# A change to a kernel

A Trainium2 kernel in raw Bass. Each change is traced through the code before it is run; then its result is given, and at the end why.

## The inputs

The reference program's inputs, by name, type and shape:

~~~text
x: float32 [8, 128, 128]
cond_1024: float32 [8, 128]
fside_Bx1x1024x16_0: float32 [8, 1, 128, 16]
L0_cond_router_W: float32 [256, 8]
L0_cond_router_bias: float32 [8]
L0_cond_w1: float32 [128, 256]
L0_cond_w3: float32 [128, 256]
L0_cond_w2: float32 [256, 128]
L0_cond_W1e: float32 [8, 128, 128]
L0_cond_W2e: float32 [8, 128, 128]
L0_ffn_router_w: float32 [8, 128]
L0_ffn_w1: float32 [128, 1536]
L0_ffn_w2: float32 [1536, 128]
L1_cond_W_z: float32 [128, 128]
L1_cond_U_z: float32 [128, 128]
L1_cond_C_z: float32 [128, 128]
L1_cond_b_z: float32 [128]
L1_cond_W_r: float32 [128, 128]
L1_cond_U_r: float32 [128, 128]
L1_cond_C_r: float32 [128, 128]
L1_cond_b_r: float32 [128]
L1_cond_W: float32 [128, 128]
L1_cond_U: float32 [128, 128]
L1_cond_C: float32 [128, 128]
L1_cond_b: float32 [128]
L1_ffn_W1: float32 [8, 128, 512]
L1_ffn_b1: float32 [8, 512]
L1_ffn_W2: float32 [8, 512, 128]
L1_ffn_b2: float32 [8, 128]
L1_ffn_gate_w: float32 [128, 8]
L1_ffn_gate_b: float32 [8]
L1_ffn_temperature: float32 []
L2_cond_W: float32 [128, 128]
L2_cond_fc_bias: float32 [128]
L2_ffn_gate_w: float32 [128, 8]
L2_ffn_gate_b: float32 [8]
L2_ffn_w1: float32 [8, 128, 512]
L2_ffn_b1: float32 [8, 512]
L2_ffn_w2: float32 [8, 512, 128]
L2_ffn_b2: float32 [8, 128]
L3_cond_Wx: float32 [128, 128]
L3_cond_Wh: float32 [128, 128]
L3_cond_b: float32 [128]
L3_ffn_P_w: float32 [64, 128]
L3_ffn_U1: float32 [12, 64]
L3_ffn_U2: float32 [12, 64]
L3_ffn_U3: float32 [12, 64]
L3_ffn_W1: float32 [12, 512, 128]
L3_ffn_W2: float32 [12, 128, 512]
L3_ffn_b2: float32 [12, 128]
~~~

## The kernel

This version passes the check below. Parts that the changes do not touch are left out, as marked.

~~~python
from contextlib import ExitStack
import concourse.bass as bass
from concourse import mybir
F32 = mybir.dt.float32
F32R = mybir.dt.float32r
ALU = mybir.AluOpType
ACT = mybir.ActivationFunctionType
AX = mybir.AxisListType
P = 128
B, T, D = 8, 128, 128
CT = 32
CHUNKS = T // CT
N = CT * B
TILES = N // P
E = 8
E3 = 12
NR3 = 3
F = 512
Q = F // P
R = 16
DA = 64
# ... lines 22 to 41 stand in the diff
    UNITS += layer_units("B", k, 0, LU - HOLD if k < CHUNKS - 1 else LU)
SLOTS = len(UNITS) + 2
AT = {u: n for n, u in enumerate(UNITS)}
# ... lines 45 to 51 stand in the diff
    return u[0] in "CF" and u[:2] != ("C", 0) or u[0] in "AB" and u[1] % 2 == 1
DOWNS = [n for n, u in enumerate(UNITS) if fills_y(u)]
# ... lines 54 to 62 stand in the diff
def x_early(n):
    stream, i, k = unit(n)
    return [("logits0", k)] if (stream, i) == ("A", 0) else [("logits1", k)] if (stream, i) == ("B", 0) else []
def x_mid(n):
    names = [(name, unit(n - lag)[2]) for name, lag, place in (
# ... lines 68 to 88 left out
def at(start, n):
    return slice(start, start + n)
def made_by_act(n):
    return sum(stream in "FAB" or stream == "C" and i > 1 for stream, i, c in UNITS[:n + 1])
class OwnOrder:
    def __init__(self, engine, sem):
        self.engine, self.sem, self.n = engine, sem, 0
# ... lines 96 to 99 left out
def adaln_ffn_program(nc, a, out):
    with ExitStack() as ctx:
        def sb(name, shape, dtype=F32, scope=ctx):
            return scope.enter_context(nc.sbuf_tensor(name, shape, dtype))
# ... lines 104 to 107 left out
        def sem(name):
            return ctx.enter_context(nc.semaphore(name))
        ident = sb("ident", [P, P])
# ... lines 111 to 128 left out
        inv_temp = sb("inv_temp", [P, 1])
# ... lines 130 to 136 left out
        xT = h3[:, B:]
# ... lines 138 to 143 left out
        c0 = (l2_in, sb("c0_odd", [P, N]))
        l1_x, l2_x = parts("l1_x", [P, N]), parts("l2_x", [P, N])
        gated = sb("gated", [P, 4, 512])
        acc_a = sb("acc_a", [P, TILES, D])
        acc_b = sb("acc_b", [P, TILES, D])
# ... lines 149 to 154 left out
        NG = TILES * NR3 * E3
        l3_cmp_a = sb("l3_cmp_a", [P, NG * E3])
        with ExitStack() as raw:
            stage = sb("stage", [P, E3 * F], scope=raw)
        l3_up_lo = sb("l3_up_lo", [P, E3, F], F32R)
        l3_up = (sb("l3_up_hi", [P, E3, F], F32R), l3_up_lo)
# ... lines 161 to 179 left out
        with ExitStack() as early:
            l0_up = sb("l0_up", [P, E, P], scope=early)
            l0_dn = sb("l0_dn", [P, E, D], scope=early)
            l0_w13 = sb("l0_w13", [P, 2, 2 * P], scope=early)
# ... lines 184 to 188 left out
            l0f_up = sb("l0f_up", [P, 12 * P], scope=early)
# ... lines 190 to 205 left out
        up, dn = ((l1_up_hi, l1_up_lo), (l2_up_hi, l2_up_lo)), (l1_dn, l2_dn)
        weighted = gated[:, 2:4, :]
        score = sb("score", [P, NG])
        sig_a = sb("sig_a", [P, NG])
# ... lines 210 to 214 left out
        gap = sb("gap", [P, NG])
        table = sb("table", [P, 1])
        comb = sb("comb", [P, NG])
# ... lines 218 to 223 stand in the diff
        okay = sb("okay", [P, E])
        combT_a = sb("combT_a", [P, N])
        combT_b = sb("combT_b", [P, N])
        pair_w = sb("pair_w", [P, 4 * D], F32R)
        U = [psum("U0"), psum("U1")]
        Y = [psum("Y0"), psum("Y1")]
# ... lines 230 to 232 left out
        consts = sem("consts")
        ld_first, ld_l0f = sem("ld_first"), sem("ld_l0f")
        ld_x, ld_small, ld_l0, ld_gru = sem("ld_x"), sem("ld_small"), sem("ld_l0"), sem("ld_gru")
        ld_l1, ld_l2, ld_w1, ld_w2 = sem("ld_l1"), sem("ld_l2"), sem("ld_w1"), sem("ld_w2")
        u_full, u_free = sem("u_full"), sem("u_free")
        y_full, y_free = sem("y_full"), sem("y_free")
        m_full, m_free = sem("m_full"), sem("m_free")
# ... lines 240 to 251 stand in the diff
        scaled_hi, scaled_all = sem("scaled_hi"), sem("scaled_all")
        l3_hid_hi, l3_hid_all = sem("l3_hid_hi"), sem("l3_hid_all")
        relu_done = sem("relu_done")
        rnn_pre, rnn_h = sem("rnn_pre"), sem("rnn_h")
        l3_consts, l3_ready, out_done = sem("l3_consts"), sem("l3_ready"), sem("out_done")
        dve_own, pool_own = sem("dve_own"), sem("pool_own")
# ... lines 258 to 299 left out
        def _(sp):
# ... lines 301 to 327 left out
        def _(pool):
# ... lines 329 to 380 left out
        def _(sc):
# ... lines 382 to 389 left out
            def gru_gates_of(step):
                sc.wait_ge(gru_zr, 2 * step + 1)
                nc.scalar.activation(zr_s[:, 1, :], HH[:, at(step % CT * B, B)], ACT.Tanh, scale=0.5).then_inc(gru_gates, 1)
                sc.wait_ge(gru_zr, 2 * step + 2)
                nc.scalar.activation(zr_s[:, 0, :], ZR[:, at(step % CT * B, B)], ACT.Tanh, scale=0.5).then_inc(gru_gates, 1)
            def gru_cand_of(step):
                sc.wait_ge(gru_hh, step + 1)
                nc.scalar.activation(cand[:, :], HH[:, at(N + step % CT * B, B)], ACT.Tanh).then_inc(gru_cand, 1)
# ... lines 398 to 401 left out
            def hidden(n):
# ... lines 403 to 405 left out
                sc.wait_ge(u_full, U_X + n + 1)
                if (stream, i) == ("C", 0):
                    nc.scalar.activation(act[:, :], U[n % 2][:, :], ACT.Tanh, scale=0.5).then_inc(e_full, 1)
                elif stream == "C":
# ... lines 410 to 417 stand in the diff
                        last = nc.scalar.activation(gated[:, n % 4, h * N:(h + 1) * N], U[n % 2][:, h * N:(h + 1) * N],
                                                    ACT.Gelu, bias=b1T[:, col:col + 1])
                    last.then_inc(ga_full, 1)
            def square_l0(n):
                stream, i, k = unit(n)
                if stream == "F":
                    sc.wait_ge(relu_done, k * 6 + i + 1)
                    nc.scalar.activation(gated[:, n % 4, :], relu[:, i % 2, :], ACT.Square).then_inc(ga_full, 1)
            def sigmoid_l0(n):
                if unit(n - 5)[:2] == ("C", 5):
                    sc.wait_ge(m_free, m_of("logits", unit(n - 5)[2]) + 1)
                    nc.scalar.activation(sig_a[:, 0:TILES * E], score[:, 0:TILES * E], ACT.Sigmoid).then_inc(l0_sig, 1)
            def softmax_tanh(count, n):
                sc.wait_ge(soft_gap, count)
# ... lines 432 to 438 left out
            def l2_input(n):
                if unit(n - 4)[:2] == ("A", LU - 1):
                    k = unit(n - 4)[2]
                    sc.wait_ge(pre_full, k + 1)
                    nc.scalar.activation(l2_in[:, :], bank_of("zp", k)[:, 0:N], ACT.Gelu).then_inc(l2_gelu, 1)
            def up_high(n):
                for l in range(2):
                    if n not in UP_HI_SLOTS[l]:
                        continue
                    e = UP_HI_SLOTS[l].index(n)
                    if e == 0:
                        sc.wait_ge((ld_l1, ld_l2)[l], 16 * L12_LOADS)
                        if l == 1:
                            sc.wait_ge(y_full, DOWNS.index(AT["C", 5, CHUNKS - 1]) + 1)
                    nc.scalar.activation(up[l][0][:, e, :], (l1_up_raw, l2_up_raw)[l][:, e, :], ACT.Copy).then_inc(up_hi, 1)
            def l3_high(n):
                if n in W1_SLOTS:
                    e = W1_SLOTS.index(n)
                    sc.wait_ge(m_full, m_of("up", e) + 1)
                    nc.scalar.activation(l3_up[0][:, e, :], bank_of("up", e)[:, :], ACT.Copy).then_inc(w1_hi, 1)
                if 0 <= n - W2_SLOT < E3:
                    e = n - W2_SLOT
# ... lines 461 to 488 stand in the diff
                                     ACT.Copy).then_inc(scaled_hi, 1)
            def idle(*_):
                pass
            def l3(c, step, route_next):
                for half in range(2):
# ... lines 494 to 497 left out
                    sc.wait_ge(u_full, U0_L3 + c * 2 + half + 1)
                    sc.wait_ge(y_full, Y0_L3 + c * Y_L3)
                    nc.scalar.activation(gated[:, half, :], U[half][:, :], ACT.Gelu).then_inc(l3_hid, 1)
                    sc.wait_ge(l3_hid, 2 * c + half + 1)
                    nc.scalar.activation(hid3[0][:, half, :], gated[:, half, :], ACT.Copy).then_inc(l3_hid_hi, 1)
# ... lines 503 to 509 left out
        def _(dve):
            own = OwnOrder(dve, dve_own)
            v = nc.vector
            def tt(out, in0, in1, op):
                return v.tensor_tensor(out=out, in0=in0, in1=in1, op=op)
            def ts(out, in0, s1, op0, s2=None, op1=None):
                if op1 is None:
                    return v.tensor_scalar(out, in0, s1, None, op0)
                return v.tensor_scalar(out, in0, s1, s2, op0, op1)
            def stt(out, in0, scalar, in1, op0, op1):
                return v.scalar_tensor_tensor(out=out, in0=in0, scalar=scalar, in1=in1, op0=op0, op1=op1)
# ... lines 521 to 524 left out
            def by_tile(bank):
                return bank[:, 0:TILES * D].rearrange("p (i d) -> p i d", i=TILES)
# ... lines 527 to 560 left out
            def gru_reset(step):
                h = h_of(step - 1)
                dve.wait_ge(gru_gates, 2 * step + 1)
                if step:
                    dve.wait_ge(gru_h, step)
                stt(rh[:, :], zr_s[:, 1, :], 1.0, h, ALU.add, ALU.mult).then_inc(gru_rh, 1)
                dve.wait_ge(gru_gates, 2 * step + 2)
                own(stt(zh[:, :], zr_s[:, 0, :], 1.0, h, ALU.add, ALU.mult))
                own(stt(keep[:, :], zh[:, :], -0.5, h, ALU.mult, ALU.add))
            def gru_update(step):
                dve.wait_ge(gru_cand, step + 1)
                own(stt(fresh[:, :], zr_s[:, 0, :], 1.0, cand[:, :], ALU.add, ALU.mult))
                stt(h_of(step), fresh[:, :], 0.5, keep[:, :], ALU.mult, ALU.add).then_inc(gru_h, 1)
            def split_l1(step):
                if step % CT not in (CT // 2 + 4, CT - 1):
                    return
                half = step % CT == CT - 1
                if half:
                    dve.wait_ge(gru_h, step + 1)
                src = h_gru[:, at(step // CT % 2 * N + half * (N // 2), N // 2)]
                cols = at(half * (N // 2), N // 2)
                own(v.tensor_copy(l1_x[0][:, cols], src))
                tt(l1_x[1][:, cols], src, l1_x[0][:, cols], ALU.subtract).then_inc(l1_split, 1)
# ... lines 584 to 600 left out
            tt(grp(score, GX, E), grp(M[1], GX, E), okay[:, :].unsqueeze(1).to_broadcast([P, GX, E]), ALU.add).then_inc(m_free, 1)
            def route_c():
                dve.wait_ge(l0_sig, 1)
                own(tt(grp(gap, GX, E), grp(sig_a, GX, E), bc[:, 0:E].unsqueeze(1).to_broadcast([P, GX, E]), ALU.add))
                top_mask(gap, GX, E, 2, (relu[:, 0, :], relu[:, 1, :]))
                own(tt(comb_x[:, :], sig_a[:, 0:SX], mask[:, 0:SX], ALU.mult))
                own(v.tensor_reduce(out=den[:, 0:GX], in_=grp(comb_x, GX, E), axis=AX.X, op=ALU.add))
                own(ts(okay[:, 0:GX], den[:, 0:GX], 1e-9, ALU.is_gt))
                own(ts(den[:, 0:GX], den[:, 0:GX], 1e-9, ALU.add))
                own(v.reciprocal(den[:, 0:GX], den[:, 0:GX]))
                own(tt(den[:, 0:GX], den[:, 0:GX], okay[:, 0:GX], ALU.mult))
                own(tt(grp(comb_x, GX, E), grp(comb_x, GX, E), over(den, GX, E), ALU.mult))
# ... lines 613 to 639 stand in the diff
                own(v.reciprocal(den[:, 0:TILES], den[:, 0:TILES]))
                own(tt(grp(comb_b, TILES, E), grp(comb_b, TILES, E), over(den, TILES, E), ALU.mult))
            PAIR = [((i * 2 + e2) * D, e2, i) for e2 in range(2) for i in range(TILES)]
            def finish(n):
                stream, i, k = unit(n)
                if (stream, i) == ("C", 0):
                    dve.wait_ge(e_full, k + 1)
                    stt(silu[:, :], act[:, :], 1.0, U[n % 2][:, :], ALU.add, ALU.mult).then_inc(silu_done, 1)
                if (stream, i) == ("C", 1):
# ... lines 649 to 677 stand in the diff
            def later_set_up():
                m = taken("mid", 0)
                v.tensor_copy(l2_uT[:, :], m[:, 0:P])
                v.tensor_copy(l2_wT[:, :], m[:, P:2 * P]).then_inc(m_free, 1)
                m = taken("mid", 1)
                tt(pair_bias[:, 0:3 * D], pair_bias[:, 0:3 * D], m[0:40, 0:3 * D], ALU.add).then_inc(m_free, 1)
                own(tt(pair_bias[:, 3 * D:], pair_bias[:, 3 * D:], cond_pair[:, :], ALU.add))
                dve.wait_ge(m_free, m_of("mid", 1) + 1)
# ... lines 686 to 691 left out
                v.tensor_copy(l3_uT[:, :], m[0:DA, 256:256 + NR3 * E3]).then_inc(m_free, 1)
                dve.wait_ge(ld_gru, 16 * GRU_LOADS)
                ts(gru_u[:, 2, :], gru_u[:, 2, :], 0.5, ALU.mult).then_inc(set_up, 1)
            def take_sums(n):
                if n == MID_SLOT + 1:
# ... lines 697 to 717 stand in the diff
                        e = UP_HI_SLOTS[l].index(n - 1)
                        dve.wait_ge(up_hi, l * E + e + 1)
                        tt(up[l][1][:, e, :], (l1_up_raw, l2_up_raw)[l][:, e, :], up[l][0][:, e, :],
                           ALU.subtract).then_inc(up_split, 1)
            def route_f(n):
                for back in (6, 7, 8):
                    stream, i, k = unit(n - back)
                    if (stream, i) == ("C", 5):
                        if back == 6:
                            f_router_compare(k + 1)
# ... lines 728 to 734 stand in the diff
                    j, e = DOWNS.index(n), i // 2
# ... lines 736 to 742 stand in the diff
                   bc[:, (1 + l) * E:(2 + l) * E].unsqueeze(1).to_broadcast([P, TILES, E]), ALU.add).then_inc(m_free, 1)
                dve.wait_ge(m_free, m_of(f"logits{l}", k) + 1)
                if l == 0:
                    own(ts(score[:, 0:S], score[:, 0:S], inv_temp[:, 0:1], ALU.mult))
                softmax_gaps(TILES, E)
            def layer_sums(n):
                stream, i, k = unit(n - 3)
                if (stream, i) == ("A", LU - 1):
                    x = x1[:, at(k * N, N)]
                    tt(x, x, taken("sum0", k)[:, 0:N], ALU.add).then_inc(m_free, 1)
                    tt(z1m[:, :].rearrange("p (t b) -> p t b", b=B), taken("zp", k)[:, N:].rearrange("p (t b) -> p t b", b=B),
                       rank_mask[:, 0:B].unsqueeze(1).to_broadcast([P, CT, B]), ALU.mult).then_inc(z_scaled, 1)
                if (stream, i) == ("B", LU - 1):
                    tt(x3[:, at(k * N, N)], x1[:, at(k * N, N)], taken("sum1", k)[:, 0:N], ALU.add).then_inc(m_free, 1)
# ... lines 757 to 804 left out
            def taken_late(n):
# ... lines 806 to 811 left out
                if 0 <= n - W2_SLOT < E3:
                    e = n - W2_SLOT
                    dve.wait_ge(w2_hi, e + 1)
                    hi, lo = [half[:, e, :, :].rearrange("p q d -> p (q d)") for half in l3_dn]
                    tt(lo, bank_of("down", e)[:, :], hi, ALU.subtract).then_inc(m_free, 1)
            def l3_first(n):
# ... lines 818 to 822 left out
                if n == L3_SCORE + 3:
                    l3_mask()
# ... lines 825 to 857 stand in the diff
                dve.wait_ge(b_full, c * (E3 // 2) + j + 1)
                bank = (HH, U[1])[j % 2]
                done = c * (E3 // 2) + j
                dve.wait_ge(scaled_all, done - 1 - E3 // 4)
                tt(weighted[:, j % 2, :].rearrange("p (e n) -> p e n", e=2), bank[:, :].rearrange("p (e n) -> p e n", e=2),
                   l3_in.unsqueeze(1).to_broadcast([P, 2, N]), ALU.mult).then_inc(b_free, 1)
# ... lines 864 to 867 left out
            def l3_scale_first(j):
# ... lines 869 to 872 left out
                tt(l3_weighted[:, j % 2, :].rearrange("p (e n) -> p e n", e=2), bank[:, :].rearrange("p (e n) -> p e n", e=2),
                   l3_in.unsqueeze(1).to_broadcast([P, 2, N]), ALU.mult).then_inc(b_free, 1)
# ... lines 875 to 884 left out
            def l3(c, route_next):
# ... lines 886 to 904 left out
                for i in range(TILES):
                    for g in range(E3 // 4):
                        j = i * (E3 // 4) + g
                        dve.wait_ge(y_full, y0 + j + 1)
                        for e4 in range(4):
                            e = 4 * g + e4
                            ins = stt(acc_a[:, i, :], Y[j % 2][:, e4 * D:(e4 + 1) * D], mix2[:, i, e:e + 1], acc_a[:, i, :],
# ... lines 912 to 922 left out
        def _(pe):
            def mm(out, lhsT, rhs, start=True, stop=True, shared=False):
                return nc.tensor.matmul(out, lhsT, rhs, start=start, stop=stop, skip_group_check=shared)
            def mm3(out, lhsT, rhs, first, last):
                mm(out, lhsT[0], rhs[0], first, False)
                mm(out, lhsT[1], rhs[0], False, False)
                return mm(out, lhsT[0], rhs[1], False, last)
# ... lines 930 to 956 left out
            def later_set_up():
                pe.wait_ge(ld_small, 16 * SMALL)
                m = bank("mid", 0)
                nc.tensor.transpose(m[:, 0:P], l2_v[:, :], ident[:, :])
                nc.tensor.transpose(m[:, P:2 * P], l2_w_in[:, :], ident[:, :]).then_inc(m_full, 1)
                m = bank("mid", 1)
                pe.wait_ge(set_up, 2)
                mm(m[0:40, 0:3 * D], cond_tok[:, 0:40], gru_c[:, :]).then_inc(m_full, 1)
                m = bank("mid", 2)
                mm(m[:, 0:2 * E * Q], b1_in[:, :], ident[0:2 * E * Q, 0:2 * E * Q])
                mm(m[:, 128:128 + DA], l3_p_in[:, :], ident[0:DA, 0:DA])
                mm(m[0:DA, 256:256 + NR3 * E3], l3_u_in[:, :], ident[0:NR3 * E3, 0:NR3 * E3]).then_inc(m_full, 1)
# ... lines 969 to 972 left out
            def gru_gates_of(step):
                if step == 0:
                    pe.wait_ge(set_up, 3)
                else:
                    pe.wait_ge(gru_h, step)
                if step % CT == 0:
                    pe.wait_ge(m_free, m_of("f", step // CT) + 1)
                    gru_inputs(step // CT)
                h = h_gru[:, at((step - 1) % (2 * CT) * B, B)]
                for g in (1, 0):
                    mm((ZR, HH)[g][:, at(step % CT * B, B)], gru_u[:, g, :], h, False, False, True).then_inc(gru_zr, 1)
            def gru_cand_of(step):
                pe.wait_ge(gru_rh, step + 1)
                mm(HH[:, at(N + step % CT * B, B)], gru_u[:, 2, :], rh[:, :], False, False, True).then_inc(gru_hh, 1)
            def rnn_inputs(c):
                if c:
                    pe.wait_ge(rnn_h, c * CT)
                mm(ZR[:, 0:N], rnn_w[:, 0, :], x3[:, at(c * N, N)], True, False, True)
            def rnn_step(step):
                if step:
                    pe.wait_ge(rnn_h, step)
                mm(ZR[:, at(step % CT * B, B)], rnn_w[:, 1, :], h3[:, at(step * B, B)], False, False, True).then_inc(rnn_pre, 1)
            def wait_hidden(n):
                stream, i, k = unit(n)
                if (stream, i) == ("C", 0):
# ... lines 998 to 1011 stand in the diff
                    pe.wait_ge(ld_l0f, 16 * L0F_LOADS)
                if (stream, i) == ("F", 0):
                    pe.wait_ge(m_free, m_of("c", k) + 1)
                if (stream, i) == ("A", 0):
                    pe.wait_ge(l1_split, 2 * (k + 1))
                if (stream, i) == ("B", 0):
                    pe.wait_ge(m_free, m_of("zp", k) + 1)
                if stream in "AB" and k == 0 and i % 2 == 0:
# ... lines 1020 to 1045 stand in the diff
                j = DOWNS.index(last_half)
                if t == 0:
                    pe.wait_ge(ga_full, made_by_act(last_half))
                    pe.wait_ge(y_free, j - 1)
                    if (e, k) == (0, 0):
                        pe.wait_ge((ld_l1, ld_l2)[stream == "B"], 16 * L12_LOADS)
                for q in range(Q):
                    hid = gated[:, (last_half - 1 + q // 2) % 4, at((q % 2) * N + t * P, P)]
# ... lines 1054 to 1072 stand in the diff
                            last = mm(y[:, t * D:(t + 1) * D], hid, l0_w2[:, h, :], h == 0, h == 1)
                        elif stream == "C":
                            last = mm(y[:, (2 * t + h) * D:(2 * t + h + 1) * D], hid, l0_dn[:, 2 * (i - 2) + h, :])
                        elif i < 2:
# ... lines 1077 to 1083 stand in the diff
                    return
                if stream == "A":
                    pe.wait_ge(gru_h, (k + 1) * CT)
                    m, x = bank("logits0", k), h_gru[:, at(k % 2 * N, N)]
                else:
                    pe.wait_ge(m_free, m_of("zp", k) + 1)
                    m, x = bank("logits1", k), l2_in
                for t, xt in enumerate(tiles(x)):
                    last = mm(m[:, t * E:(t + 1) * E], xt, gate_w[:, int(stream == "B"), :])
                last.then_inc(m_full, 1)
# ... lines 1094 to 1100 stand in the diff
                    transpose_tiles(bank("f", k), acc_b)
                stream, i, k = unit(n - 5)
                if (stream, i) == ("C", 5):
                    pe.wait_ge(m_free, m_of("c", k) + 1)
# ... lines 1105 to 1108 left out
            def layer_sum(n):
# ... lines 1110 to 1114 left out
                pe.wait_ge(m_free, m_of(f"w{l}", k) + 1)
                mm(m[:, 0:N], b2[l][:, :], (combT_a, combT_b)[l][:, :], True, False, True)
                pe.wait_ge(y_free, DOWNS.index(n - 3) + 1)
# ... lines 1118 to 1125 left out
            def l2_inner(n):
                if unit(n - 3)[:2] == ("A", LU - 1):
# ... lines 1128 to 1130 left out
                    pe.wait_ge(m_free, m_of("sum0", k) + 1)
                    mm(m[:, 0:N], l2_wT[:, :], x, False, False, True)
                    mm(m[:, N:], l2_v[:, :], x, False, True, True).then_inc(m_full, 1)
            def comb_transposed(n):
                for l, stream in enumerate("AB"):
                    if unit(n - 6)[:2] == (stream, 0):
# ... lines 1137 to 1139 left out
                        for t in range(TILES):
                            last = mm(m[0:E, t * P:(t + 1) * P], (comb_a, comb_b)[l][:, t * E:(t + 1) * E], ident[:, :])
                        last.then_inc(m_full, 1)
# ... lines 1143 to 1148 stand in the diff
                                                   stage[:, e * F + q * P:e * F + (q + 1) * P], ident[:, :])
                    last.then_inc(m_full, 1)
            def transpose_w2(n):
# ... lines 1152 to 1188 left out
            def l3_first(n):
                if n == L3_ADDR:
                    l3_address(0, m_of("addr", 0), bank_of("addr", 0))
                if n == L3_SCORE:
# ... lines 1193 to 1205 stand in the diff
                        rnn_inputs(step // CT)
                    rnn_step(step)
                sums_l0(n)
                layer_sum(n)
# ... lines 1210 to 1227 stand in the diff
                if j == 1:
                    layer_sum(len(UNITS) + 2)
            def l3(c, step, route_next):
# ... lines 1231 to 1309 left out
~~~

## The check

Each version is built for the chip and then run in the instruction-level simulator with its race detector on. The run must end, and the outputs must be finite and agree with the reference within bounds. A version can fail by a data race, a semaphore race, a deadlock, NaN or inf, wrong values, a read of memory that it has not written, or a refusal by the build. The simulator fills memory that was never written with NaN and refuses most reads of bytes that still belong to an earlier tile. The race detector takes semaphore waits and drains, with what follows from them, as order. Queue order serves between TensorE's matmuls and transposes, except in the row-tile case below; on another engine it does not order a compute instruction's write after an earlier compute instruction's read, whatever the distance. It also counts as data races, when nothing orders them, two engines on one PSUM bank and 32-partition quadrant, reads included; two matmuls from different row tiles of one tiling mode into one bank and quadrant; and two Pool instructions in which different Q7 cores both read or both write the same 16 partitions, the cores being counted from each operand's start partition. A wait on an engine's compute instruction covers its earlier compute instructions. Most reads of SBUF or PSUM bytes last written under another tensor's name are refused, padding included.

## Change 1, to the kernel above

~~~diff
--- before.py
+++ after.py
@@ -22,20 +22,18 @@
 LU = E * Q // 2
 RSQRT2 = 0.5 ** 0.5
 L0_EARLY = "C0 C1 C2 C3 F0 F1 F2 F3 F4 F5 C4 C5".split()
-L0_LATE = "C0 C1 C2 C3 F0 F1 C4 C5 F2 F3 F4 F5".split()
+L0_LATE = "C0 C1 C2 C3 C4 C5 F0 F1 F2 F3 F4 F5".split()
 L0_UNITS = [("C", i, 0) for i in range(6)]
 for k in range(1, CHUNKS):
     for u in L0_LATE if k == CHUNKS - 1 else L0_EARLY:
         L0_UNITS += [(u[0], int(u[1]), k if u[0] == "C" else k - 1)]
 L0_UNITS += [("F", i, CHUNKS - 1) for i in range(6)]
 HOLD = 4
-TAKES = 8
 MID_SLOT = 7
-W1_EARLY = E3 - TAKES
 GRU_SLOT = L0_UNITS.index(("F", 5, 0)) + 5
 def layer_units(stream, k, first=0, last=LU):
     return [(stream, i, k) for i in range(first, last)]
-UNITS = L0_UNITS[:-HOLD] + [("W", W1_EARLY + i, 0) for i in range(TAKES)] + layer_units("A", 0) + L0_UNITS[-HOLD:]
+UNITS = L0_UNITS[:-HOLD] + layer_units("A", 0) + L0_UNITS[-HOLD:]
 UNITS += layer_units("B", 0, 0, LU - HOLD)
 for k in range(1, CHUNKS):
     UNITS += layer_units("A", k) + layer_units("B", k - 1, LU - HOLD)
@@ -45,7 +43,7 @@
 A_START = AT["A", 0, 0]
 C3 = AT["A", 0, CHUNKS - 1]
 UP_HI_SLOTS = [8 + e for e in range(E)], [A_START + 4 + 2 * e for e in range(E)]
-W1_SLOTS = [AT["A", 2 * e + 1, 1] for e in range(W1_EARLY)]
+W1_SLOTS = [AT["A", e + 1, CHUNKS - 1] for e in range(E3)]
 def unit(n):
     return UNITS[n] if 0 <= n < len(UNITS) else ("", 0, 0)
 def fills_y(u):
@@ -54,9 +52,12 @@
 def gru_steps(n):
     if n >= A_START:
         return [n - A_START + CT] if n - A_START < (CHUNKS - 1) * CT else []
-    if n < GRU_SLOT:
-        return []
-    return [n - GRU_SLOT]
+    return []
+def beat(n, quarter):
+    g = 4 * (n - GRU_SLOT) + quarter
+    if not GRU_SLOT <= n < A_START or g // 3 >= CT or g % 3 == 2:
+        return None, None
+    return (g // 3, None) if g % 3 == 0 else (None, g // 3)
 def rnn_steps(n):
     return [2 * (n - C3), 2 * (n - C3) + 1] if C3 <= n < C3 + CT else []
 L3_ADDR, L3_SCORE, L3_DW, W2_SLOT = [AT["B", i, CHUNKS - 1] for i in (1, 5, 12, 3)]
@@ -218,6 +219,7 @@
         comb_x = sb("comb_x", [P, T * B // P * E])
         comb_a = sb("comb_a", [P, TILES * E])
         comb_b = sb("comb_b", [P, TILES * E])
+        comb_f = [comb_b, sb("comb_odd", [P, TILES * E])]
         mix2 = sb("mix2", [P, TILES, E3])
         top = sb("top", [P, E])
         den = sb("den", [P, E])
@@ -240,12 +242,12 @@
         e_full, ga_full, gd_full = sem("e_full"), sem("ga_full"), sem("gd_full")
         l3_hid = sem("l3_hid")
         set_up = sem("set_up")
-        acc_third, l0_sig, silu_done = sem("acc_third"), sem("l0_sig"), sem("silu_done")
+        l0_sig, silu_done = sem("l0_sig"), sem("silu_done")
         gru_zr, gru_gates, gru_rh = sem("gru_zr"), sem("gru_gates"), sem("gru_rh")
         gru_hh, gru_cand, gru_h = sem("gru_hh"), sem("gru_cand"), sem("gru_h")
         l1_split, z_scaled, pre_full, l2_gelu = sem("l1_split"), sem("z_scaled"), sem("pre_full"), sem("l2_gelu")
         up_hi, up_split = sem("up_hi"), sem("up_split")
-        w1_hi, w1_split, w2_hi = sem("w1_hi"), sem("w1_split"), sem("w2_hi")
+        w1_hi, w2_hi = sem("w1_hi"), sem("w2_hi")
         zeros, scaled_odd = sem("zeros"), sem("scaled_odd")
         soft_gap, soft_tanh, comb_ready = sem("soft_gap"), sem("soft_tanh"), sem("comb_ready")
         b_full, b_free = sem("b_full"), sem("b_free")
@@ -410,8 +412,6 @@
                     nc.scalar.activation(gated[:, n % 4, :], U[n % 2][:, :], ACT.Gelu).then_inc(ga_full, 1)
                 elif stream == "F":
                     nc.scalar.activation(relu[:, i % 2, :], U[n % 2][:, :], ACT.Relu).then_inc(relu_done, 1)
-                elif stream == "W":
-                    nc.scalar.activation(l3_up[0][:, i, :], U[n % 2][:, :], ACT.Copy).then_inc(w1_hi, 1)
                 else:
                     for h in range(2):
                         col = (stream == "B") * E * Q + 2 * i + h
@@ -461,28 +461,35 @@
                     sc.wait_ge(m_full, m_of("down", e) + 1)
                     nc.scalar.activation(l3_dn[0][:, e, :, :].rearrange("p q d -> p (q d)"), bank_of("down", e)[:, :],
                                          ACT.Copy).then_inc(w2_hi, 1)
-            for n in range(SLOTS):
+            for n in range(A_START):
+                for quarter in range(4):
+                    gates, cand_step = beat(n, quarter)
+                    if gates is not None:
+                        gru_gates_of(gates)
+                    if cand_step is not None:
+                        gru_cand_of(cand_step)
+                    if quarter == 2:
+                        hidden(n)
+                    if quarter == 3:
+                        sigmoid_l0(n)
+                        square_l0(n)
+                        up_high(n)
+            for n in range(A_START, SLOTS):
                 steps, rnn = gru_steps(n), rnn_steps(n)
-                for step in steps[:1]:
+                for step in steps:
                     gru_gates_of(step)
                     gru_cand_of(step)
                 for step in rnn[:1]:
                     rnn_step(step)
                 l2_input(n)
                 hidden(n)
+                l3_high(n - 1)
                 for step in rnn[1:]:
                     rnn_step(step)
                 sigmoid_l0(n)
                 routing(n)
-                for step in steps[1:]:
-                    gru_gates_of(step)
                 square_l0(n)
-                if n == A_START - 3:
-                    nc.scalar.activation(table[:, :], inv_temp[:, :], ACT.Gelu)
                 up_high(n)
-                l3_high(n - 1)
-                for step in steps[1:]:
-                    gru_cand_of(step)
             for j in range(E3 // 2):
                 sc.wait_ge(b_free, j + 1)
                 nc.scalar.activation(scaled[0][:, 2 * j:2 * j + 2, :].rearrange("p e n -> p (e n)"), l3_weighted[:, j % 2, :],
@@ -613,27 +620,26 @@
                 own(ts(okay[:, 0:GX], okay[:, 0:GX], -0.5, ALU.mult, 0.5, ALU.add))
                 own(tt(grp(mask, GX, E), grp(mask, GX, E), over(okay, GX, E), ALU.mult))
                 own(tt(comb_x[:, :], comb_x[:, :], mask[:, 0:SX], ALU.add))
-            def add_experts(count, bank, pieces, acc, comb, first=False, part=range(2 * TILES)):
-                dve.wait_ge(y_full, count)
-                for n, (col, i, e) in enumerate(pieces):
-                    if n not in part:
-                        continue
-                    src = Y[bank][:, col:col + D]
-                    weight = comb[:, i * E + e:i * E + e + 1]
-                    if first and n < TILES:
-                        ins = ts(acc[:, i, :], src, weight, ALU.mult)
-                    else:
-                        ins = stt(acc[:, i, :], src, weight, acc[:, i, :], ALU.mult, ALU.add)
-                    if n == len(pieces) - 1:
-                        ins.then_inc(y_free, 1)
-                        dve.wait_ge(y_free, count)
-                    elif n % TILES == TILES - 1:
-                        own(ins)
+            def add_expert(j, pieces, part, acc, comb, first=False):
+                if part == 0:
+                    dve.wait_ge(y_full, j + 1)
+                col, i, row, e = pieces[part]
+                src, weight = Y[j % 2][:, col:col + D], comb[:, row * E + e:row * E + e + 1]
+                if first and part < TILES:
+                    ins = ts(acc[:, i, :], src, weight, ALU.mult)
+                else:
+                    ins = stt(acc[:, i, :], src, weight, acc[:, i, :], ALU.mult, ALU.add)
+                if part == len(pieces) - 1:
+                    ins.then_inc(y_free, 1)
+                    dve.wait_ge(y_free, j + 1)
+                elif part % TILES == TILES - 1:
+                    own(ins)
             S = TILES * E
             def f_router_compare(k):
                 dve.wait_ge(l0_sig, k + 1)
                 rank_compare(sig_a, TILES, E, (cmp_a, cmp_b))
-            def f_router_weights():
+            def f_router_weights(k):
+                comb_b = comb_f[k % 2]
                 own(tt(comb_b[:, :], sig_a[:, 0:S], mask[:, 0:S], ALU.mult))
                 own(v.tensor_reduce(out=den[:, 0:TILES], in_=grp(comb_b, TILES, E), axis=AX.X, op=ALU.add))
                 own(ts(den[:, 0:TILES], den[:, 0:TILES], 1e-20, ALU.add))
@@ -649,29 +655,23 @@
                     dve.wait_ge(u_full, U_X + n + 1)
                     dve.wait_ge(silu_done, k + 1)
                     stt(gated[:, n % 4, :], silu[:, :], 0.5, U[n % 2][:, :], ALU.mult, ALU.mult).then_inc(gd_full, 1)
-            def add_l0(n, half):
+            def add_l0(n, part):
                 stream, i, k = unit(n)
                 if not stream or stream not in "CF" or n not in DOWNS:
                     return
-                j, part = DOWNS.index(n), range(half * TILES, (half + 1) * TILES)
+                j = DOWNS.index(n)
                 if (stream, i) == ("C", 1):
-                    if half == 0:
-                        return
-                    dve.wait_ge(y_full, j + 1)
-                    v.tensor_copy(comb_a[:, :], comb_x[:, k * S:(k + 1) * S])
-                    v.tensor_copy(acc_a[:, :, :], by_tile(Y[j % 2])).then_inc(y_free, 1)
-                    dve.wait_ge(y_free, j + 1)
+                    if part == 0:
+                        dve.wait_ge(y_full, j + 1)
+                        v.tensor_copy(acc_a[:, :, :], by_tile(Y[j % 2])).then_inc(y_free, 1)
+                        dve.wait_ge(y_free, j + 1)
                 elif stream == "C":
-                    add_experts(j + 1, j % 2, [(c, t, 2 * (i - 2) + e2) for c, e2, t in PAIR], acc_a, comb_a, part=part)
-                    if i == 5 and half == 1:
-                        ts(acc_a[:, :, :], acc_a[:, :, :], 1.0 / 3.0, ALU.mult).then_inc(acc_third, 1)
-                elif i == 0:
-                    if half == 1:
-                        add_experts(j + 1, j % 2, [(c, t, e2) for c, e2, t in PAIR], acc_b, comb_b, first=True)
-                elif i == 1:
-                    add_experts(j + 1, j % 2, [(c, t, 2 + e2) for c, e2, t in PAIR], acc_b, comb_b, part=part)
-                elif half == 0:
-                    add_experts(j + 1, j % 2, [(t * D, t, 2 + i) for t in range(TILES)], acc_b, comb_b)
+                    experts = [(c, t, k * TILES + t, 2 * (i - 2) + e2) for c, e2, t in PAIR]
+                    add_expert(j, experts, part, acc_a, comb_x)
+                elif i < 2:
+                    add_expert(j, [(c, t, t, 2 * i + e2) for c, e2, t in PAIR], part, acc_b, comb_f[k % 2], i == 0)
+                elif part < TILES:
+                    add_expert(j, [(t * D, t, t, 2 + i) for t in range(TILES)], part, acc_b, comb_f[k % 2])
             def taken(*name):
                 dve.wait_ge(m_full, m_of(*name) + 1)
                 return bank_of(*name)
@@ -697,21 +697,16 @@
                     later_set_up()
                 if n - 1 in W1_SLOTS:
                     e = W1_SLOTS.index(n - 1)
-                    dve.wait_ge(w1_hi, TAKES + e + 1)
+                    dve.wait_ge(w1_hi, e + 1)
                     tt(l3_up[1][:, e, :], bank_of("up", e)[:, :], l3_up[0][:, e, :], ALU.subtract).then_inc(m_free, 1)
                 stream, i, k = unit(n - 4)
                 if (stream, i) == ("C", 5):
-                    v.tensor_copy(c0[k % 2][:, :], taken("c", k)[:, 0:N]).then_inc(m_free, 1)
+                    ts(c0[k % 2][:, :], taken("c", k)[:, 0:N], 1.0 / 3.0, ALU.mult).then_inc(m_free, 1)
                 if (stream, i) == ("F", 5):
                     tt(x1[:, at(k * N, N)], xT[:, at(k * N, N)], taken("f", k)[:, 0:N], ALU.add).then_inc(m_free, 1)
                 stream, i, k = unit(n - 5)
                 if (stream, i) == ("C", 5):
                     v.tensor_copy(score[:, 0:S], taken("logits", k)[:, 0:S]).then_inc(m_free, 1)
-            def take_w1(n):
-                stream, e, _ = unit(n)
-                if stream == "W":
-                    dve.wait_ge(w1_hi, e - W1_EARLY + 1)
-                    tt(l3_up[1][:, e, :], U[n % 2][:, :], l3_up[0][:, e, :], ALU.subtract).then_inc(w1_split, 1)
             def up_low(n):
                 for l in range(2):
                     if n - 1 in UP_HI_SLOTS[l]:
@@ -728,7 +723,7 @@
                         elif back == 7:
                             rank_mask_top(TILES, E, 2, (cmp_a, cmp_b))
                         else:
-                            f_router_weights()
+                            f_router_weights(k)
             def add_layer(n):
                 stream, i, k = unit(n)
                 if stream and stream in "AB" and i % 2 == 1:
@@ -736,7 +731,8 @@
                     acc, comb_l = ((acc_a, comb_a), (acc_b, comb_b))[stream == "B"]
                     if e == 0:
                         dve.wait_ge(comb_ready, 2 * k + (stream == "B") + 1)
-                    add_experts(j + 1, j % 2, [(t * D, t, e) for t in range(TILES)], acc, comb_l, e == 0)
+                    for part in range(TILES):
+                        add_expert(j, [(t * D, t, t, e) for t in range(TILES)], part, acc, comb_l, e == 0)
             def routing_scores(l, k):
                 bank = taken(f"logits{l}", k)
                 tt(grp(score, TILES, E), grp(bank, TILES, E),
@@ -825,33 +821,48 @@
                 if n == L3_SCORE + 4:
                     softmax_terms(2 * CHUNKS + 1, GR, E3)
                     softmax_combine(GR, E3, comb)
-            for n in range(SLOTS):
+            for n in range(A_START):
+                for quarter in range(4):
+                    gates, cand_step = beat(n, quarter)
+                    if gates is not None:
+                        gru_reset(gates)
+                    if cand_step is not None:
+                        gru_update(cand_step)
+                        split_l1(cand_step)
+                    if quarter == 0:
+                        finish(n - 1)
+                        if n == 2:
+                            route_c()
+                        route_f(n)
+                    if quarter == 2:
+                        take_sums(n)
+                    add_l0(n - 3, quarter)
+                    if quarter == 3:
+                        up_low(n)
+            for n in range(A_START, SLOTS):
                 steps = gru_steps(n)
                 taken_late(n - 1)
-                if steps:
-                    gru_reset(steps[0])
+                for step in steps:
+                    gru_reset(step)
                 finish(n - 1)
-                if n == 2:
-                    route_c()
-                add_l0(n - 3, 0)
+                route_f(n)
+                later = unit(n - 3)[:2] == ("F", 0)
+                if not later:
+                    add_l0(n - 3, 0)
+                    add_l0(n - 3, 1)
                 if unit(n - 3)[1] == LU - 1:
                     add_layer(n - 3)
-                if steps:
-                    gru_update(steps[0])
-                route_f(n)
-                take_w1(n)
+                for step in steps:
+                    gru_update(step)
                 take_sums(n)
-                for step in steps[1:]:
-                    gru_reset(step)
-                add_l0(n - 3, 1)
+                for part in range(0 if later else 2, 4):
+                    add_l0(n - 3, part)
                 layer_sums(n)
                 routing(n)
                 l3_first(n)
                 if unit(n - 3)[1] != LU - 1:
                     add_layer(n - 3)
                 up_low(n)
-                for step in steps[1:]:
-                    gru_update(step)
                 for step in steps:
                     split_l1(step)
             def l3_scale(c, j):
@@ -998,14 +1009,29 @@
                     pe.wait_ge(silu_done, k + 1)
                 elif (stream, i) == ("C", 1):
                     pe.wait_ge(gd_full, k + 1)
-                elif stream == "W":
-                    pe.wait_ge(w1_split, i - W1_EARLY + 1)
                 else:
                     pe.wait_ge(ga_full, made_by_act(n))
-            def project(n):
+            def project(n, halves=(0, 1)):
                 stream, i, k = unit(n)
                 if not stream:
                     return
+                if 0 in halves:
+                    project_waits(n)
+                for h in halves:
+                    u = U[n % 2][:, h * N:(h + 1) * N]
+                    if stream in "AB":
+                        cols = at((2 * i + h) % Q * P, P)
+                        last = mm3(u, [w[:, i // 2, cols] for w in up[stream == "B"]],
+                                   [x[:, :] for x in (l1_x, l2_x)[stream == "B"]], True, True)
+                    elif stream == "F":
+                        last = mm(u, l0f_up[:, at((2 * i + h) * P, P)], c0[k % 2][:, :])
+                    else:
+                        w = l0_w13[:, i, h * P:(h + 1) * P] if i < 2 else l0_up[:, 2 * (i - 2) + h, :]
+                        last = mm(u, w, xT[:, k * N:(k + 1) * N])
+                if 1 in halves:
+                    last.then_inc(u_full, 1)
+            def project_waits(n):
+                stream, i, k = unit(n)
                 if n == 0:
                     pe.wait_ge(ld_l0, 16 * L0_LOADS)
                 if (stream, i, k) == ("F", 0, 0):
@@ -1020,26 +1046,6 @@
                     pe.wait_ge(up_split, (stream == "B") * E + i // 2 + 1)
                 if n >= 2:
                     wait_hidden(n - 2)
-                if stream == "W":
-                    if i == W1_EARLY:
-                        pe.wait_ge(ld_w1, 16)
-                    for q in range(Q):
-                        last = nc.tensor.transpose(U[n % 2][:, q * P:(q + 1) * P],
-                                                   stage[:, i * F + q * P:i * F + (q + 1) * P], ident[:, :])
-                    last.then_inc(u_full, 1)
-                    return
-                for h in range(2):
-                    u = U[n % 2][:, h * N:(h + 1) * N]
-                    if stream in "AB":
-                        cols = at((2 * i + h) % Q * P, P)
-                        last = mm3(u, [w[:, i // 2, cols] for w in up[stream == "B"]],
-                                   [x[:, :] for x in (l1_x, l2_x)[stream == "B"]], True, True)
-                    elif stream == "F":
-                        last = mm(u, l0f_up[:, at((2 * i + h) * P, P)], c0[k % 2][:, :])
-                    else:
-                        w = l0_w13[:, i, h * P:(h + 1) * P] if i < 2 else l0_up[:, 2 * (i - 2) + h, :]
-                        last = mm(u, w, xT[:, k * N:(k + 1) * N])
-                last.then_inc(u_full, 1)
             def down_layer(n):
                 stream, i, k = unit(n)
                 e, t, last_half = i // 2, i % 2, n + (i % 2 == 0)
@@ -1054,19 +1060,20 @@
                     last = mm(Y[j % 2][:, t * D:(t + 1) * D], hid, dn[stream == "B"][:, e, q, :], q == 0, q == Q - 1)
                 if t == 1:
                     last.then_inc(y_full, 1)
-            def down(n):
+            def down(n, halves=(0, 1)):
                 stream, i, k = unit(n)
-                if not stream or stream == "W" or (stream, i) == ("C", 0):
+                if not stream or (stream, i) == ("C", 0):
                     return
                 if stream in "AB":
                     down_layer(n)
                     return
                 j = DOWNS.index(n)
-                wait_hidden(n)
-                if j >= 2:
-                    pe.wait_ge(y_free, j - 1)
+                if 0 in halves:
+                    wait_hidden(n)
+                    if j >= 2:
+                        pe.wait_ge(y_free, j - 1)
                 y = Y[j % 2]
-                for t in range(TILES):
+                for t in halves:
                     for h in range(2):
                         hid = gated[:, n % 4, h * N + t * P:h * N + (t + 1) * P]
                         if stream == "C" and i == 1:
@@ -1077,7 +1084,8 @@
                             last = mm(y[:, (2 * t + h) * D:(2 * t + h + 1) * D], hid, l0f_dn[:, 2 * i + h, :])
                         else:
                             last = mm(y[:, t * D:(t + 1) * D], hid, l0f_dn[:, 2 * i + h, :], h == 0, h == 1)
-                last.then_inc(y_full, 1)
+                if 1 in halves:
+                    last.then_inc(y_full, 1)
             def logits(n):
                 stream, i, k = unit(n)
                 if not stream or stream not in "AB" or i:
@@ -1094,7 +1102,7 @@
             def sums_l0(n):
                 stream, i, k = unit(n - 4)
                 if (stream, i) == ("C", 5):
-                    pe.wait_ge(acc_third, k + 1)
+                    pe.wait_ge(y_free, DOWNS.index(n - 4) + 1)
                     transpose_tiles(bank("c", k), acc_a)
                 if (stream, i) == ("F", 5):
                     pe.wait_ge(y_free, DOWNS.index(n - 4) + 1)
@@ -1143,6 +1151,8 @@
             def transpose_w1(n):
                 if n in W1_SLOTS:
                     e = W1_SLOTS.index(n)
+                    if e == 0:
+                        pe.wait_ge(ld_w1, 16)
                     m = bank("up", e)
                     for q in range(Q):
                         last = nc.tensor.transpose(m[:, q * P:(q + 1) * P],
@@ -1193,13 +1203,28 @@
                     l3_scores(m_of("addr", 0), m_of("score", 0), bank_of("score", 0))
                 if n == L3_DW:
                     l3_weights(0, m_of("dw", 0), bank_of("dw", 0))
-            for n in range(SLOTS):
-                steps, rnn = gru_steps(n), rnn_steps(n)
-                for step in steps[:1]:
+            for n in range(A_START):
+                for quarter in range(4):
+                    gates, cand_step = beat(n, quarter)
+                    if gates is not None:
+                        gru_gates_of(gates)
+                    if cand_step is not None:
+                        gru_cand_of(cand_step)
+                    if quarter < 2:
+                        project(n, (quarter,))
+                    else:
+                        if quarter == 2:
+                            sums_l0(n)
+                        down(n - 2, (quarter - 2,))
+                if n == MID_SLOT:
+                    later_set_up()
+            for n in range(A_START, SLOTS):
+                rnn = rnn_steps(n)
+                for step in gru_steps(n):
                     gru_gates_of(step)
                 logits(n)
                 project(n)
-                for step in steps[:1]:
+                for step in gru_steps(n):
                     gru_cand_of(step)
                 for step in rnn[:1]:
                     if step % CT == 0:
@@ -1210,18 +1235,12 @@
                 l2_pre(n)
                 comb_transposed(n)
                 down(n - 2)
-                for step in steps[1:]:
-                    gru_gates_of(step)
                 for step in rnn[1:]:
                     rnn_step(step)
-                if n == MID_SLOT:
-                    later_set_up()
                 transpose_w1(n)
                 l2_inner(n)
                 l3_first(n)
                 transpose_w2(n)
-                for step in steps[1:]:
-                    gru_cand_of(step)
             pe.wait_ge(l3_consts, 1)
             for j in range(E3 // 2):
                 l3_broadcast(0, j)
~~~

### Trace

1. Hunks in order.
 - `L0_LATE`, `TAKES`, `W` units: unit order changes, W units vanish, `W1_SLOTS` becomes A1..A12 of chunk 3.
 - `beat`: chunk-0 GRU steps by quarter slot.
 - `comb_f`: adds `comb_odd` [P,16], 64 bytes.
 - Semaphores `acc_third`, `w1_split` removed.
 - ACT: W branch removed, quarter loop before `A_START`, `l3_high(n - 1)` moved up, table warm-up removed.
 - DVE: `add_experts` becomes `add_expert` (one piece), weights from `comb_x`/`comb_f`, the 1/3 moves to the `c0` copy, quarter loop, `later` case.
 - PE: `project` and `down` split in halves; `sums_l0` waits `y_free`; `ld_w1` wait moves to `transpose_w1`; quarter loop.

2. Slot numbers. C0..C5 of chunk 0 take 0-5; the k=1 block takes 6-17 (F(0) at 10-15, C4,C5 at 16,17); k=2 takes 18-29; k=3 takes C0..C5 at 30-35 and F(2) at 36-41; F(3) starts at 42. With `HOLD` 4, F0(3)=42, F1(3)=43, `A_START`=44, A(0)=44-59, F2..F5(3)=60-63, B0(0)=64. `GRU_SLOT`=15+5=20.

3. Are all 32 GRU steps of chunk 0 issued? `g = 4 * (n - GRU_SLOT) + quarter` runs 0..95 for n=20..43. Gates at g=0,3,...,93 and candidates at g=1,...,94 give steps 0..31. Slot 44 continues with `n - A_START + CT`=32. `split_l1` fires at steps 20 and 31, so `l1_split` is 2 before A0. At step 20 the first half reads steps 0-15, covered by `dve.wait_ge(gru_h, step)` in the reset. No step is missing.

4. Does the quartering deadlock? Within a quarter each engine does gates or candidate first. PE candidate waits `gru_rh`, made by the DVE reset one quarter earlier; the DVE reset waits ACT, which waits `gru_zr` from PE at the head of the same quarter. Next gates wait `gru_h`, from the DVE update two quarters earlier. ACT `hidden(n)` in quarter 2 needs PE quarters 0 and 1 of n. PE `project_waits(n)` needs ACT at n-2, or `finish(n-2)` on DVE at n-1. PE `down(n-2)` waits `y_free` j-1, from the adds at n-1 or earlier. DVE `take_sums(n)` in quarter 2 needs PE `sums_l0(n)`, issued in quarter 2 before `down`, and its `y_free` comes from DVE at n-1. The slot-7 set-up on PE waits for DVE slot 8 quarter 2; before that DVE needs only `u_full` of 7 and `y_full` of slot 5, both issued before the set-up. No cycle.

5. PSUM halves. U[n%2] half 0 is written after `wait_hidden(n - 2)`; half 1 needs nothing more. C0's readers are covered by `silu_done`, C1's by `gd_full`, F's by `ga_full` after Square. Y is written after `y_free` j-1 and signalled only by half 1; DVE part 0 waits `y_full`, and parts 1-3 precede `y_free`. Accumulation groups close inside each half (`h == 0, h == 1`), so `has_written` clearing loses nothing. GRU matmuls in between go to ZR/HH.

6. `add_expert` indices. For C, `row*E+e` with row=k*TILES+t equals the old `k * S + t * E + e` copy. F0 uses e2, F1 2+e2, F2.. 2+i, as before. Part 1 of four is followed by `own`, so part 2 sees part 0; part 3 carries `y_free` and waits. For two pieces part 1 carries it. `comb_x` is produced at slot 2, first read at slot 5.

7. `comb_f` timing. Weights of k are written at C5+8: 13, 25, 37, 43. F0(k) is added at 13 (`route_f` in quarter 0 precedes `add_l0`), 25, 39, 45. At slot 43 F(2) is still being added (39-44) from `comb_b`, while k=3 writes `comb_odd`. F(3) reads `comb_odd` up to slot 66, so layer routing into `comb_b` cannot hurt it. Closed.

8. `acc_a` reuse without `acc_third`. C5 at s is transposed at s+4, before `down(s+2)` in that PE slot. Next C1 at s+2 is copied at s+5 after `y_full`, incremented by that later `down`, and TensorE order covers the transposes. All C5 pieces are in before `pe.wait_ge(y_free, DOWNS.index(n - 4) + 1)`. Scaling after transposition gives the same mathematical value. Closed.

9. `acc_b` reuse: F5(2)=41 is transposed at 45, while F0(3)=42 has its `y_full` already at 44. Would DVE overwrite early? F0(3) is added at n=45, in the second loop, where `later` is true: parts 0-3 follow `take_sums(45)`, whose `taken("f", 2)` waits for the transposes and sum. Earlier chunks leave six units between F5 and F0. The hazard is closed by the `later` branch.

10. Routing scratch: C5(2)=29 and C5(3)=35 are six apart. Weights(2) finish at 37; sigmoid(3) at 40 waits `m_free` of logits(3), issued later on DVE. `sig_a` is safe. `c0[1]` for k=3 is rewritten at 39; F(1) projected by 27. The `m_full` wait orders it.

11. W1. `stage` and `l3_up_lo` plausibly share bytes: expert e is transposed from `stage`, ACT waits `m_full`, DVE waits `w1_hi` e+1, then writes low part e, and later experts' stage bytes remain untouched. `ld_w1` is waited at e=0. The `w1_split` waits left with the W units. `w1_hi` counts 1..12 in slot order. ACT `l3_high(n - 1)` stands before `routing(n)`, while DVE `take_sums(n)` precedes its `routing(n)`, so a softmax handshake cannot lock against it. A(3) starts at 140, when GRU steps have ended.

12. Order of M banks. New neighbours: logits0(0) at slot 44 against f(2) at 45; w0 at A6 against up 5 in the same slot. If DVE freed logits0 one slot late, `take_sums(45)` would free f first. The lines of `routing(n)` are left out; the same-slot takes of `layer_sums` and the L0 logits fit order 44, 45. For w0, the deciding lines are also left out; a same-slot take precedes `take_sums(A7)`. Nothing printed shows an inversion.

13. Slot tables: `UP_HI_SLOTS[1]` is 48..62, with low parts by 63, before B0 at 64. L2's high write waits for C5(3)'s `y_full`, slot 37. `f` 1 is ready at 31 for GRU inputs at 44, `f` 2 at 45 for slot 76. Fine.

14. Weighing. No certain fault appears. The riskiest new access is the F0(3) write of `acc_b` beside the F5(2) transposes, closed by `for part in range(0 if later else 2, 4)` after `take_sums(n)`. The remaining doubt is the unseen bank order in step 12. The forecast is a pass.

Verdict before the run: it passes the check (chance of passing: 79 in 100).

### Result

The version passed the check. It also gave the right result on a Trainium2 chip.

## Why change 1 passed

A near version failed with a data race:

~~~text
RaceCondition: Single-core race (core 0)
WRITE(sig_a) without proper synchronization with prior op READ(sig_a) which is DVE instruction #395, but this WRITE is only synchronized with DVE instructions through #392.
Prior Instruction I-2794 : DVE TensorTensor wait:S[dve_own]>=185 out=[dt.float32@comb_b_set:[[16, 128], [1, 16]]] in=[dt.float32@sig_a_set:[[72, 128], [1, 16]], dt.float32@mask_set:[[72, 128], [1, 16]]] op=AluOpType.mult  update:S[dve_own]++1
Current Instruction I-599 : ACT Activation wait:S[soft_gap]>=1 out=[dt.float32@sig_a_set:[[72, 128], [1, 16]]] in=[dt.float32@gap_set:[[72, 128], [1, 16]], 0, 0.5, 0] func=ActivationFunctionType.Tanh  update:S[soft_tanh]++1
~~~

From that version to this one (the hunks that bear on the fault; 2 others are left out):

~~~diff
--- before.py
+++ after.py
@@ -23,5 +23,5 @@
 RSQRT2 = 0.5 ** 0.5
 L0_EARLY = "C0 C1 C2 C3 F0 F1 F2 F3 F4 F5 C4 C5".split()
-L0_LATE = "C0 C1 C2 C3 F0 F1 C4 C5 F2 F3 F4 F5".split()
+L0_LATE = "C0 C1 C2 C3 C4 C5 F0 F1 F2 F3 F4 F5".split()
 L0_UNITS = [("C", i, 0) for i in range(6)]
 for k in range(1, CHUNKS):
@@ -220,4 +220,5 @@
         comb_a = sb("comb_a", [P, TILES * E])
         comb_b = sb("comb_b", [P, TILES * E])
+        comb_f = [comb_b, sb("comb_odd", [P, TILES * E])]
         mix2 = sb("mix2", [P, TILES, E3])
         top = sb("top", [P, E])
@@ -638,5 +639,6 @@
                 dve.wait_ge(l0_sig, k + 1)
                 rank_compare(sig_a, TILES, E, (cmp_a, cmp_b))
-            def f_router_weights():
+            def f_router_weights(k):
+                comb_b = comb_f[k % 2]
                 own(tt(comb_b[:, :], sig_a[:, 0:S], mask[:, 0:S], ALU.mult))
                 own(v.tensor_reduce(out=den[:, 0:TILES], in_=grp(comb_b, TILES, E), axis=AX.X, op=ALU.add))
@@ -668,7 +670,7 @@
                     add_expert(j, experts, part, acc_a, comb_x)
                 elif i < 2:
-                    add_expert(j, [(c, t, t, 2 * i + e2) for c, e2, t in PAIR], part, acc_b, comb_b, i == 0)
+                    add_expert(j, [(c, t, t, 2 * i + e2) for c, e2, t in PAIR], part, acc_b, comb_f[k % 2], i == 0)
                 elif part < TILES:
-                    add_expert(j, [(t * D, t, t, 2 + i) for t in range(TILES)], part, acc_b, comb_b)
+                    add_expert(j, [(t * D, t, t, 2 + i) for t in range(TILES)], part, acc_b, comb_f[k % 2])
             def taken(*name):
                 dve.wait_ge(m_full, m_of(*name) + 1)
@@ -722,5 +724,5 @@
                             rank_mask_top(TILES, E, 2, (cmp_a, cmp_b))
                         else:
-                            f_router_weights()
+                            f_router_weights(k)
             def add_layer(n):
                 stream, i, k = unit(n)
~~~

The easiest place to break is `sig_a`. The expert weights read it at the last C5 plus 8, and the first layer softmax overwrites it with ACT `Tanh` once `soft_gap` is 1.

With the W units gone, `A_START` is 44. The near version still had "F0 F1 C4 C5" in `L0_LATE`, so C5(3) sat at slot 37 and `f_router_weights` fell in slot 45. The message names both accesses: DVE #395 reads `sig_a` into `comb_b`, while the ACT write is ordered only after DVE through #392. In a slot `route_f(n)` precedes `routing(n)`, so the softmax gaps likely came from slot 44; those lines are left out.

The new `L0_LATE` puts C5(3) at 35 and the weights at 43. They now precede the gaps on DVE, and the wait on `soft_gap` covers the read, since a wait on an engine's compute instruction covers its earlier compute instructions; that rule is the check's.

The starting kernel had the old order too. Its eight W units put `A_START` at 52, after slot 45.

Moving to 43 has a price: F(2) is added until slot 44. `comb_f[k % 2]` keeps chunk 3's weights out of `comb_b`. A version with the new order but one buffer was not run.

The trace in hindsight. The forecast was right. Step 7 did most: weights at 43, F(2) added through 44, separate buffers by parity. Step 10 closed `sig_a` only against `sigmoid(3)` and never tested the softmax `Tanh`, the write in the message; the trace therefore has half of the reason.

Step 9 is false in "Earlier chunks leave six units between F5 and F0": there are six between 15 and 22, but eight between 27 and 36.

Step 12's bank order was a guess on left-out lines. Step 11's shared bytes of `stage` rest on printed lines: the scope `raw` closes before `l3_up_lo` is allocated, so only the address that the allocator picks was inferred. The pass settles that the simulator met no deadlock or race in either place.

To carry over. When removed units bring a later phase forward, recount for each shared scratch buffer the last delayed read of the old phase against the first write of the new one. If a reorder moves a producer earlier, check also that the previous chunk has finished reading its output buffer.
